# A change to a kernel

A Trainium2 kernel in raw Bass. Each change is traced through the code before it is run; then its result is given, and at the end why.

## The inputs

From the reference program:

~~~python
kernel_name = 'mk_prb_d2_jaxref_r8_2f1d19'
~~~

The reference program's inputs, by name, type and shape:

~~~text
L0_attn_x: float32 [8, 512, 128]
L0_attn_Wq: float32 [128, 128]
L0_attn_bq: float32 [128]
L0_attn_Wk: float32 [2, 128, 128]
L0_attn_bk: float32 [2, 128]
L0_attn_Wv: float32 [2, 128, 128]
L0_attn_bv: float32 [2, 128]
L0_attn_Wo: float32 [128, 128]
L0_attn_bo: float32 [128]
L0_attn_ln_g: float32 [128]
L0_attn_ln_b: float32 [128]
L0_ffn_router_w: float32 [8, 128]
L0_ffn_router_b: float32 [8]
L0_ffn_expert_w: float32 [8, 128, 128]
L0_ffn_expert_b: float32 [8, 128]
L1_attn_wq: float32 [128, 128]
L1_attn_wk: float32 [128, 128]
L1_attn_wv: float32 [128, 128]
L1_attn_wgq: float32 [128, 64]
L1_attn_wgk: float32 [128, 64]
L1_attn_wgv: float32 [128, 64]
L1_attn_r_out_w: float32 [64, 128]
L1_attn_gate_local_w: float32 [16, 8]
L1_attn_gate_remote_w: float32 [16, 8]
L1_attn_w_out: float32 [128, 128]
L1_ffn_gate_w: float32 [8, 128]
L1_ffn_w1: float32 [8, 128, 512]
L1_ffn_b1: float32 [8, 512]
L1_ffn_w2: float32 [8, 512, 128]
L1_ffn_b2: float32 [8, 128]
~~~

## The kernel

This version passes the check below. Parts that the changes do not touch are left out, as marked.

~~~python
from contextlib import ExitStack
import concourse.bass as bass
from concourse import mybir
F32 = mybir.dt.float32
BF16 = mybir.dt.bfloat16
I32 = mybir.dt.int32
ALU = mybir.AluOpType
ACT = mybir.ActivationFunctionType
AX = mybir.AxisListType.X
P = 128
EPS = 1e-5
NEG = -1e30
BAD_ROW = 1 << 20
class Chain:
    def __init__(self, eng, sem):
        self.eng, self.sem, self.n = eng, sem, 0
    def after(self, ins):
        ins.then_inc(self.sem, 1)
        self.n += 1
    def sync(self):
        self.eng.wait_ge(self.sem, self.n)
    def link(self, ins):
        self.after(ins)
        self.sync()
    def restart(self):
        self.sync()
        self.eng.sem_clear(self.sem)
        self.n = 0
def build(nc, d, out, sorted0, sorted1, ydram):
    B, S, C = d["L0_attn_x"].shape
    E = d["L0_ffn_router_w"].shape[0]
    F = d["L1_ffn_w1"].shape[2]
    NK = d["L0_attn_Wk"].shape[0]
    LAT = d["L1_attn_wgq"].shape[1]
    H, LH, HD, W, NL = 16, 8, 8, 32, 64
    T = S // P
    NT = B * T
    FC = F // P
    ROW = C + 2
# ... lines 40 to 42 left out
    NB = S // W
    G = 4
    HB = NB // 2
    SCORE = float(HD) ** -0.5
    assert C == P and NK == 2 and B % 2 == 0
    x_v = d["L0_attn_x"].rearrange("b (t p) c -> p (b t) c", p=P)
    out_v = out.rearrange("b (t p) c -> p (b t) c", p=P)
    y_v = ydram.rearrange("(k n p) c -> p k n c", p=P, k=2)
    ctx = ExitStack()
    with ctx:
        def sb(name, shape, dt=F32):
            return ctx.enter_context(nc.sbuf_tensor(name, shape, dt))
        def sem(name):
            return ctx.enter_context(nc.semaphore(name))
# ... lines 57 to 131 left out
        SPACE = 20620
# ... lines 133 to 135 left out
        def start_views(n=0):
            at[0] = n
        def view(n, parts=P, dt=F32):
            a = arena[0:parts, at[0]:at[0] + n]
            at[0] += n
            assert at[0] <= limit[0], at[0]
            return a if dt == F32 else a.bitcast(dt)
        psum = ctx.enter_context(nc.psum_tensor("psum", [P, 8, 512], F32))
# ... lines 144 to 150 left out
        s_chain = sem("s_chain")
# ... lines 152 to 164 left out
        s_root = sem("s_root")
        s_rt = sem("s_rt")
        s_rex = sem("s_rex")
        s_rps = sem("s_rps")
# ... lines 169 to 172 left out
        def alone(eng):
            eng.sem_inc(s_alone, 1)
        def phase_end(eng, n):
            eng.drain().then_inc(s_phase, 1)
            eng.wait_ge(s_phase, 3 * n)
        def xnT(b, lo=0, hi=S):
            return xnT_all[:, b * (W + S) + W + lo:b * (W + S) + W + hi]
# ... lines 180 to 186 left out
        N_W = 15
        def load_list(eng, sem_, pairs):
            for dst, src in pairs:
                eng.dma_start(dst, src).then_inc(sem_, 16)
        def x_loads(sp):
            for b in range(B):
                sp.dma_start(x_all[:, b * T:(b + 1) * T, :], x_v[:, b * T:(b + 1) * T, :]).then_inc(s_x[b], 16)
        def setup_loads(act):
            load_list(act, s_w, [
                (raw[:, 0, :], d["L0_attn_Wq"]),
                (raw[:, 1:3, :], d["L0_attn_Wk"].rearrange("k o c -> o k c")),
                (raw[:, 3:5, :], d["L0_attn_Wv"].rearrange("k o c -> o k c")),
                (raw[:, 5, :], d["L0_attn_Wo"]),
                (raw_r[:, 0, :], d["L0_ffn_router_w"]),
                (raw_r[:, 1, :], d["L1_ffn_gate_w"]),
                (raw_e, d["L0_ffn_expert_w"].rearrange("e o c -> o e c")),
                (raw_b, d["L1_ffn_b1"].rearrange("e (j f) -> (e j) f", f=P)),
                (lng[:, :], d["L0_attn_ln_g"].rearrange("(c o) -> c o", o=1)),
                (lnb[:, :], d["L0_attn_ln_b"].rearrange("(c o) -> c o", o=1)),
                (bo_row[:, :], d["L0_attn_bo"].rearrange("(o c) -> o c", o=1)),
                (brow[:, 0:C], d["L0_attn_bq"].partition_broadcast(3)),
                (brow[:, C:3 * C], d["L0_attn_bk"].rearrange("k c -> (k c)").partition_broadcast(3)),
                (bv_bc[:, :, :], d["L0_attn_bv"].partition_broadcast(P)),
                (rb_bc[:, :], d["L0_ffn_router_b"].partition_broadcast(P))])
        N_W2 = 11
        def late_loads(sp):
            def prefill(dst, sem_):
                v = dst.rearrange("(n p) c -> p n c", p=P)
                sp.dma_start(v, pre_row.unsqueeze(1).to_broadcast([P, dst.shape[0] // P, ROW])).then_inc(sem_, 16)
# ... lines 216 to 257 left out
            def keep(view, pattern, base, mult, fill=0.0, op=ALU.is_ge):
                ch.link(g.affine_select(out=view, in_=view, compare_op=op, fill=fill, base=base, pattern=pattern,
                                        channel_multiplier=mult))
# ... lines 261 to 296 left out
        def setup_pe_bias(pe):
            pe.wait_ge(s_seta, 2)
            pe.wait_ge(s_setv, 4)
            pe.matmul(psum[:, 7, 0:C], lnb[:, 0:1].to_broadcast([C, P]), woT[:, :], start=True, stop=False)
            pe.matmul(psum[:, 7, 0:C], ones_row, bo_row[:, :], start=False, stop=True).then_inc(s_tr, 1)
        def setup_act(act):
            act.wait_ge(s_w, 16 * N_W)
            act.wait_ge(s_tr, 1)
            act.activation(rwT[:, :, :].rearrange("p a e -> p (a e)"), psum[:, 4, 2 * C:2 * C + 2 * E],
                           ACT.Copy).then_inc(s_seta, 1)
            act.activation(woT[:, :], psum[:, 4, C:2 * C], ACT.Copy).then_inc(s_seta, 1)
            act.activation(wog[:, :], psum[:, 4, C:2 * C], ACT.Copy, scale=lng[:, 0:1]).then_inc(s_seta, 1)
            act.activation(b1T[:, :], psum[:, 4, 3 * C:3 * C + E * FC], ACT.Copy).then_inc(s_seta, 1)
            act.wait_ge(s_tr, 2)
            act.activation(weT, psum[:, 5:7, :].rearrange("p a (b c) -> p (a b) c", c=C), ACT.Copy).then_inc(s_seta, 1)
        N_SETA = 5
        def setup_dve(v):
            v.wait_ge(s_tr, 1)
            v.tensor_tensor(wqT[:, :], psum[:, 3, 0:C], ident[:, :], ALU.add).then_inc(s_setv, 1)
            v.tensor_tensor(wkT[:, :].rearrange("p (k c) -> p k c", k=NK),
                            psum[:, 3, C:3 * C].rearrange("p (k c) -> p k c", k=NK),
                            ident[:, :].unsqueeze(1).to_broadcast([P, NK, C]), ALU.add).then_inc(s_setv, 1)
            v.tensor_tensor(wvT[:, 0, :], psum[:, 3, 3 * C:4 * C], ident[:, :], ALU.add).then_inc(s_setv, 1)
            v.tensor_tensor(wvT[:, 1, :], psum[:, 7, 0:C], ident[:, :], ALU.add).then_inc(s_setv, 1)
        def setup_dve_bias(v):
            v.wait_ge(s_tr, 3)
            v.tensor_copy(brow[:, 3 * C:4 * C], psum[0:3, 7, 0:C]).then_inc(s_setv, 1)
        N_SETV = 5
        def biases_pool(g):
            g.wait_ge(s_w, 16 * N_W)
            g.wait_ge(s_setv, N_SETV)
            g.tensor_copy(bparts[:, 0, :], brow).then_inc(s_bp, 1)
            g.wait_ge(s_bp, 1)
            g.tensor_tensor(bres, brow, bparts[:, 0, :], ALU.subtract).then_inc(s_bp, 1)
            g.wait_ge(s_bp, 2)
            g.tensor_copy(bparts[:, 1, :], bres).then_inc(s_bp, 1)
            g.wait_ge(s_bp, 3)
            g.tensor_tensor(bres, bres, bparts[:, 1, :], ALU.subtract).then_inc(s_bp, 1)
            g.wait_ge(s_bp, 4)
            g.tensor_copy(bparts[:, 2, :], bres).then_inc(s_bp, 1)
            g.wait_ge(s_bp, 5)
            for k in range(3):
                g.tensor_scalar(bparts[:, k, :], bparts[:, k, :], ident[0:3, k:k + 1], None, ALU.mult).then_inc(s_bp, 1)
            g.wait_ge(s_bp, 8)
            g.tensor_tensor(bparts[:, 0, :], bparts[:, 0, :], bparts[:, 1, :], ALU.add).then_inc(s_bp, 1)
            g.wait_ge(s_bp, 9)
            g.tensor_tensor(b3[0:3, :], bparts[:, 0, :], bparts[:, 2, :], ALU.add).then_inc(s_bp, 1)
        N_BP = 10
        def layer1_dve(v):
            ch = Chain(v, s_chain)
            v.wait_ge(s_w2, 16 * N_W2)
            v.wait_ge(s_const, 3)
            ch.link(v.tensor_reduce(head_m[:, :], block1[:, :].rearrange("p (g h) -> p h g", g=G), AX, ALU.add))
            ch.after(v.tensor_scalar(head_m[:, :], head_m[:, :], SCORE, None, ALU.mult))
            ch.after(v.tensor_scalar(gk_m[:, :], block1[0:64, :], SCORE, None, ALU.mult))
            ch.after(v.tensor_scalar(wgk[:, :], wgk[:, :], NL / S, None, ALU.mult))
            ch.after(v.tensor_scalar(wgv[:, :], wgv[:, :], NL / S, None, ALU.mult))
            ch.after(v.tensor_scalar(wout[:, :], wout[:, :], 0.5, None, ALU.mult))
            ch.link(v.tensor_tensor(glr[:, :, :], glr[:, :, :], wq1[:, :].unsqueeze(1).to_broadcast([C, 2, C]),
                                    ALU.mult))
            ch.link(v.tensor_reduce(wg16[:, :, :], glr[:, :, :].rearrange("p a (h e) -> p a h e", e=HD), AX,
                                    ALU.add))
            ch.after(v.tensor_copy(wgate[:, :, :, :], wg16[:, :, :].unsqueeze(3).to_broadcast([C, 2, H, HD])))
            ch.restart()
        def batch(bt):
            return bt[0] + bt[1] * 2
        def two_deep(eng, stage):
            stage(eng, None, (0, 0))
            for i in range(B // 2 - 1):
                stage(eng, (0, i), (1, i))
                stage(eng, (1, i), (2, i))
            stage(eng, (B - 2, 0), (B - 1, 0))
            stage(eng, (B - 1, 0), None)
        start_views(8200)
        yl = [view(T * C).rearrange("p (t c) -> p t c", t=T) for _ in range(2)]
        s_yl = [sem(f"s_yl{r}") for r in range(2)]
        s_yu = sem("s_yu")
        s_rn = sem("s_rn")
        NP2 = B // 2
        def flat(a, n):
            return a[:, n:n + 1, :].rearrange("p a c -> p (a c)")
        def norm_dve(v, layer):
            def statistics(i):
                ch = Chain(v, s_chain)
                tiles = [i * 2 * T + t for t in range(2 * T)]
                if layer:
                    for t, n in enumerate(tiles):
                        if t % T == 0:
                            v.wait_ge(s_yl[t // T], 16 * (i + 1))
                        xt = flat(x_all, n)
                        ch.after(v.scalar_tensor_tensor(out=xt, in0=yl[t // T][:, t % T, :],
                                                        scalar=gate[:, 0, n:n + 1], in1=xt,
                                                        op0=ALU.mult, op1=ALU.add))
                    ch.sync()
                    v.sem_inc(s_yu, 2)
                for t, n in enumerate(tiles):
                    if not layer and t % T == 0:
                        v.wait_ge(s_x[n // T], 16)
                    ch.after(v.bn_stats(flat(st_all, n), flat(x_all, n)))
                ch.sync()
                me, qe, mo, qo = (st_all[:, i * 2 * T:(i + 1) * 2 * T, k] for k in (1, 2, 4, 5))
                m, rs, q = (a[:, i * 2 * T:(i + 1) * 2 * T] for a in (mean, rstd, nq))
                ch.after(v.tensor_tensor(m, me, mo, ALU.add))
                ch.after(v.tensor_tensor(rs, me, mo, ALU.subtract))
                ch.link(v.tensor_tensor(q, qe, qo, ALU.add))
                ch.link(v.tensor_tensor(rs, rs, rs, ALU.mult))
                ch.link(v.scalar_tensor_tensor(out=rs, in0=rs, scalar=C / 4.0, in1=q, op0=ALU.mult, op1=ALU.add))
                v.tensor_scalar(rs, rs, 1.0 / C, EPS, ALU.mult, ALU.add).then_inc(s_stat, 1)
                ch.restart()
            def rows(i):
                ch = Chain(v, s_chain)
                m, rs = (a[:, i * 2 * T:(i + 1) * 2 * T] for a in (mean, rstd))
                v.wait_ge(s_root, NP2 * layer + i + 1)
                alone(v)
                ch.link(v.reciprocal(rs, rs))
                ch.link(v.scalar_tensor_tensor(out=m, in0=m, scalar=-0.5, in1=rs, op0=ALU.mult, op1=ALU.mult))
                for b in (2 * i, 2 * i + 1):
                    for t in range(T):
                        n = b * T + t
                        ins = v.tensor_scalar(xr_all[:, n, 0:C], flat(x_all, n), rstd[:, n:n + 1], mean[:, n:n + 1],
                                              ALU.mult, ALU.add)
                    ins.then_inc(s_xn, 1)
                ch.restart()
            statistics(0)
            for i in range(1, NP2):
                statistics(i)
                rows(i - 1)
                if i == 2 and not layer:
                    setup_dve(v)
            rows(NP2 - 1)
            if not layer:
                setup_dve_bias(v)
            v.wait_ge(s_lg, B * (layer + 1))
            src = psum[:, 2, 0:NT * E].rearrange("p (t e) -> p t e", t=NT)
            if layer:
                v.tensor_copy(lg[:, :, :], src).then_inc(s_lgu, 1)
            else:
                v.tensor_tensor(lg[:, :, :], src, rb_bc[:, :].unsqueeze(1).to_broadcast([P, NT, E]),
                                ALU.add).then_inc(s_lgu, 1)
        def norm_pe(pe, layer):
            def stage(pe, prev, cur):
                if cur:
                    b = batch(cur)
                    k = b + B * layer
                    pe.wait_ge(s_xn, k + 1)
                    if k >= 2:
                        pe.wait_ge(s_xT, k - 1)
                    for t in range(T):
                        mm = pe.transpose(psum[:, b % 2, t * P:(t + 1) * P], xr_all[:, b * T + t, 0:C], ident[:, :])
                    mm.then_inc(s_tp, 1)
                if prev:
                    b = batch(prev)
                    pe.wait_ge(s_xT, b + (B * layer + 1))
                    for t in range(T):
                        mm = pe.matmul(psum[:, 2, b * (T * E) + t * E:b * (T * E) + (t + 1) * E],
                                       xnT(b, t * P, (t + 1) * P), rwT[:, layer, :], start=True, stop=True)
                    mm.then_inc(s_lg, 1)
            two_deep(pe, stage)
        def norm_act(act, layer):
            def root(i):
                rs = rstd[:, i * 2 * T:(i + 1) * 2 * T]
                act.wait_ge(s_stat, i + (NP2 * layer + 1))
                act.activation(rs, rs, ACT.Sqrt).then_inc(s_root, 1)
            def channels(i):
                for b in (2 * i, 2 * i + 1):
                    act.wait_ge(s_tp, B * layer + b + 1)
                    act.activation(xnT(b), psum[:, b % 2, :], ACT.Copy).then_inc(s_xT, 1)
            root(0)
            root(1)
            if not layer:
                setup_act(act)
            for i in range(NP2):
                if i + 2 < NP2:
                    root(i + 2)
                channels(i)
        def bc_e(a):
            return a.unsqueeze(2).to_broadcast([P, NT, E])
        def routing_dve(v, layer):
            ch = Chain(v, s_chain)
            nt = NT1 if layer else NT0
# ... lines 477 to 479 left out
            ch.sync()
            v.engine_nop().then_inc(s_rt, 1)
            def first_of(dst, src, peak):
                ch.link(v.tensor_tensor(rc[:, :, :], src, bc_e(peak), ALU.is_equal))
                ch.link(v.tensor_tensor(rc[:, :, :], rc[:, :, :],
                                        desc[:, :].unsqueeze(1).to_broadcast([P, NT, E]), ALU.mult))
                ch.link(v.tensor_reduce(tie[:, :], rc[:, :, :], AX, ALU.max))
                ch.link(v.tensor_tensor(dst, rc[:, :, :], bc_e(tie[:, :]), ALU.is_equal))
            first_of(m1[:, :, :], lg[:, :, :], top[:, :])
            mask = m1
            if layer:
                ch.link(v.tensor_scalar(rd[:, :, :], m1[:, :, :], NEG, None, ALU.mult))
                ch.link(v.tensor_tensor(rd[:, :, :], rd[:, :, :], lg[:, :, :], ALU.add))
                ch.link(v.tensor_reduce(top[:, :], rd[:, :, :], AX, ALU.max))
                first_of(m2[:, :, :], rd[:, :, :], top[:, :])
                ch.link(v.tensor_tensor(mb[:, :, :], m1[:, :, :], m2[:, :, :], ALU.add))
            else:
                ch.link(v.tensor_copy(mb[:, :, :], mask[:, :, :]))
            v.engine_nop().then_inc(s_rt, 1)
            v.wait_ge(s_rex, layer + 1)
            ch.link(v.tensor_reduce(den[:, :], ex[:, :, :], AX, ALU.add))
# ... lines 501 to 518 left out
            ch.link(v.tensor_tensor(rd[:, :, :], rd[:, :, :], before, ALU.add))
            v.engine_nop().then_inc(s_rt, 1)
            c3 = cmp_[:, 0:E * NT].rearrange("p (e t) -> p e t", e=E)
            ch.link(v.tensor_tensor(c3, cnt[:, :].unsqueeze(2).to_broadcast([P, E, NT]),
# ... lines 523 to 525 left out
            ch.link(v.tensor_copy(src2[:, :], cnt[:, :]))
            step = 1
            while step < E:
                ch.after(v.tensor_copy(dst2[:, 0:step], src2[:, 0:step]))
                ch.link(v.tensor_tensor(dst2[:, step:E], src2[:, step:E], src2[:, 0:E - step], ALU.add))
                src2, dst2 = dst2, src2
                step *= 2
            ch.link(v.tensor_tensor(dst2[:, :], src2[:, :], cnt[:, :], ALU.subtract))
            ch.link(v.tensor_scalar(dst2[:, :], dst2[:, :], float(P), None, ALU.mult))
            ch.link(v.tensor_tensor(rd[:, :, :], rd[:, :, :], dst2[:, :].unsqueeze(1).to_broadcast([P, NT, E]),
                                    ALU.add))
            for c, m in ((0, m1), (1, m2))[:layer + 1]:
                ch.link(v.tensor_tensor(rc[:, :, :], rd[:, :, :], m[:, :, :], ALU.mult))
                ch.link(v.tensor_reduce(slotf[:, :], rc[:, :, :], AX, ALU.add))
                ch.link(v.tensor_copy(slot[:, c, :], slotf[:, :]))
            c4 = cmp_[:, 0:nt * E].rearrange("p (k e) -> p k e", e=E)
            ch.link(v.tensor_tensor(c4, kidx[:, 0:nt].unsqueeze(2).to_broadcast([P, nt, E]),
                                    src2[:, :].unsqueeze(1).to_broadcast([P, nt, E]), ALU.is_ge))
            ch.link(v.tensor_reduce(kexp[:, 0:nt], c4, AX, ALU.add))
            ch.link(v.tensor_scalar(expert[:, layer, 0:nt], kexp[:, 0:nt], float(E - 1), None, ALU.min))
            ch.restart()
            v.engine_nop().then_inc(s_slot, 1)
        def routing_act(act, layer):
            act.wait_ge(s_rt, 3 * layer + 1)
            act.activation(ex[:, :, :], ra[:, :, :], ACT.Exp).then_inc(s_rex, 1)
        def routing_pe(pe, layer):
            pe.wait_ge(s_rt, 3 * layer + 2)
            m = mb[:, :, :].rearrange("p t e -> p (t e)")
            pe.matmul(psum[:, 6, 0:NT * E], lower[:, :], m, start=True, stop=True)
            pe.matmul(psum[:, 7, 0:NT * E], onesb[:, 0:P], m, start=True, stop=True).then_inc(s_rps, 1)
        def scatter_pool(g, layer, choice, dst):
            g.wait_ge(s_slot, layer + 1)
            g.wait_ge(s_xn, B * (layer + 1))
            g.wait_ge(s_pre[layer], 16)
            for t in range(NT):
                if layer:
                    g.wait_ge(c_sxr, choice * NT + t + 1)
                g.indirect_dma_start(out=dst, out_offset=bass.IndirectOffsetOnAxis(ap=slot[:, choice, t:t + 1], axis=0),
                                     in_=xr_all[:, t, :], in_offset=None, bounds_check=dst.shape[0] - 1,
                                     oob_is_err=False).then_inc(s_sc, 16)
        NKN = T * NK * H
        NQN = T * H
        NN = NKN + NQN
        NG = C + 1
        limit[0] = SPACE + E * F
        start_views()
        a_uk = view(B * 2 * S)
        a_zqs = view(B * S)
        a_nn = view(B * NN)
        both = at[0]
        a_uq = [view(S) for _ in range(2)]
        a_tk = [view(2 * S) for _ in range(2)]
        a_sq = [view(S) for _ in range(2)]
        a_k2 = view(2 * S)
        assert at[0] - both <= 6600
        start_views(both)
        a_kh = [view(2 * S).rearrange("p (t k c) -> p t k c", t=T, k=NK) for _ in range(2)]
        a_G = view(2 * NG).rearrange("p (k c) -> p k c", k=NK)
        a_GT = view(2 * C).rearrange("p (k c) -> p k c", k=NK)
        a_s = view(2 * C).rearrange("p (k c) -> p k c", k=NK)
        a_bd = view(C)
        a_on = view(S).rearrange("p (t c) -> p t c", t=T)
        a_oT = view(S)
        a_w = view(S)
        g_y = view(4 * C).rearrange("p (j c) -> p j c", j=4)
        g_xT = view(4 * P)
        a_o = [view(S).rearrange("p (t c) -> p t c", t=T) for _ in range(2)]
        assert at[0] - both <= 6600
        start_views(both + 6600)
        g_x = [view(4 * ROW).rearrange("p (j c) -> p j c", j=4) for _ in range(2)]
        g_w = [view(8 * C).rearrange("p (j a c) -> p j a c", j=4, a=2) for _ in range(2)]
        limit[0] = SPACE
        small = [cmp_[:, k:k + n] for k, n in ((0, NKN), (NKN, NQN), (NKN + NQN, NQN), (NKN + 2 * NQN, T),
                                               (NKN + 2 * NQN + T, T), (NKN + 2 * NQN + 2 * T, T))]
        a_kn, a_rq, a_ve, a_rl, a_nb = small[0], small[1:3], small[3], small[4], small[5]
        (a_q, a_tqr, a_uqr, a_zqr, a_sqr, a_nsq, a_nsu, a_k, a_tkr, a_ukr, a_k2r, a_red, a_root, b_all) = (
            sem(n) for n in ("a_q a_tqr a_uqr a_zqr a_sqr a_nsq a_nsu a_k a_tkr a_ukr a_k2r a_red a_root "
                             "b_all").split())
        (b_kh, b_g, b_gs, b_gt, b_gts, b_st, b_bd, b_out, b_ve, b_sq, b_rl, b_on, b_oTp, b_oTs, b_wo, b_w, b_xu) = (
# ... lines 605 to 612 left out
        NGR = NT0 // 4
        assert NGR == B + 2
        def group_loads(sp):
            sp.wait_ge(s_w2, 16 * N_W2)
            sp.wait_ge(s_seta, N_SETA)
            sp.wait_ge(s_sc, 16 * NT)
            for grp in range(NGR):
                group_load(sp, grp)
# ... lines 621 to 633 left out
        def before(grp):
            return (grp[0] - 1, grp[1]) if grp[0] else None
        def uses(bt):
            return bt[1] + bt[0] // 2
        def group_pe_transposes(pe, grp):
            r = grp[0] % 2
            pe.wait_ge(g_ld[r], (uses(grp) + 1) * 16)
            alone(pe)
            for j in range(4):
                mm = pe.transpose(psum[:, 1, j * P:(j + 1) * P], g_x[r][:, j, 0:C], ident[:, :])
            mm.then_inc(g_xTp, 1)
        def group_pe_products(pe, grp):
            r = grp[0] % 2
            pe.wait_ge(g_wl[r], (uses(grp) + 1) * 64)
            alone(pe)
            pe.wait_ge(g_xTr, batch(grp) + 1)
            alone(pe)
            pe.wait_ge(g_yr, batch(grp) + 1)
            alone(pe)
            for j in range(4):
                mm = pe.matmul(psum[:, 3, j * C:(j + 1) * C], g_xT[:, j * P:(j + 1) * P], g_w[r][:, j, 0, :], start=True,
                               stop=True)
            mm.then_inc(g_yp, 1)
        def group_act(act, grp):
            act.wait_ge(g_xTp, batch(grp) + 1)
            act.activation(g_xT, psum[:, 1, :], ACT.Copy).then_inc(g_xTr, 1)
        def group_numbers(v, grp):
            r = grp[0] % 2
            v.wait_ge(g_ld[r], (uses(grp) + 1) * 16)
            alone(v)
            if grp[0] >= 2:
                v.wait_ge(g_sc[r], uses(grp) * 64)
                alone(v)
            v.tensor_copy(g_id[r][:, :].unsqueeze(2), g_x[r][:, :, C + 1:C + 2].bitcast(I32)).then_inc(g_idr, 1)
        def group_results(v, grp):
            r = grp[0] % 2
            v.wait_ge(g_yp, batch(grp) + 1)
            alone(v)
            last = (grp[0] - 1, grp[1])
            if grp[0] >= 1:
                v.wait_ge(g_sc[1 - r], (uses(last) + 1) * 64)
                alone(v)
            v.tensor_tensor(g_y, psum[:, 3, :].rearrange("p (j c) -> p j c", j=4), g_w[r][:, :, 1, :],
                            ALU.add).then_inc(g_yr, 1)
        def group_pool(g, grp):
            r = grp[0] % 2
            g.wait_ge(g_idr, batch(grp) + 1)
            alone(g)
            g.wait_ge(g_yr, batch(grp) + 2)
            alone(g)
            for j in range(4):
                g.indirect_dma_start(out=ydram, out_offset=bass.IndirectOffsetOnAxis(
                    ap=g_id[r][:, j:j + 1], axis=0), in_=g_y[:, j, :], in_offset=None,
                    bounds_check=ydram.shape[0] - 1, oob_is_err=False).then_inc(g_sc[r], 16)
        def feat_pe(pe, prev, cur):
            if cur:
                b, r = batch(cur), cur[0] % 2
                pe.wait_ge(a_uqr, b + 1)
                pe.matmul(psum[:, r, :], b3[:, 0:C], onesb[:, :], start=True, stop=False)
                pe.matmul(psum[:, r, :], wqT[:, :], xnT(b), start=False, stop=True).then_inc(a_q, 1)
                pe.wait_ge(a_ukr, b + 1)
                for t in range(T):
                    o = psum[:, 2 + 2 * r + t // 2, (t % 2) * 2 * C:(t % 2 + 1) * 2 * C]
                    pe.matmul(o, onesb[:, 0:P], b3[:, C:3 * C], start=True, stop=False)
                    mm = pe.matmul(o, xnT(b, t * P, (t + 1) * P), wkT[:, :], start=False, stop=True)
                mm.then_inc(a_k, 1)
            if prev:
                b, r = batch(prev), prev[0] % 2
                pe.wait_ge(a_sqr, b + 1)
                pe.wait_ge(a_nsu, b + 1)
                for t in range(T):
                    mm = pe.matmul(psum[:, 6 + r, t * H:(t + 1) * H], a_sq[r][:, t * P:(t + 1) * P],
                                   block1[:, :], start=True, stop=True)
                mm.then_inc(a_nsq, 1)
        def keys_psum(r):
            return psum[:, 2 + 2 * r:4 + 2 * r, :].rearrange("p a c -> p (a c)")
        def feat_act(act, prev, cur):
            if cur:
                b, r = batch(cur), cur[0] % 2
                act.wait_ge(a_q, b + 1)
                act.wait_ge(a_zqr, b + 1)
                act.activation(a_uq[r], psum[:, r, :], ACT.Tanh, scale=0.5).then_inc(a_tqr, 1)
                act.wait_ge(a_k, b + 1)
                act.wait_ge(a_ukr, b + 1)
                act.activation(a_tk[r], keys_psum(r), ACT.Tanh, scale=0.5).then_inc(a_tkr, 1)
            if prev:
                b = batch(prev)
                act.wait_ge(a_ukr, b + 3)
                act.wait_ge(a_red, b + 1)
                act.activation(a_k2, a_uk[:, bass.ds(b * 2 * S, 2 * S)], ACT.Square, bias=1.0).then_inc(a_k2r, 1)
            if cur:
                b, r = batch(cur), cur[0] % 2
                act.wait_ge(a_uqr, b + 3)
                act.wait_ge(a_nsq, b)
                act.activation(a_sq[r], a_uq[r], ACT.Square, bias=1.0).then_inc(a_sqr, 1)
        def feat_dve(v, prev, cur):
            if cur:
                b, r = batch(cur), cur[0] % 2
                v.wait_ge(a_tqr, b + 1)
                v.scalar_tensor_tensor(out=a_uq[r], in0=a_uq[r], scalar=1.0, in1=psum[:, r, :], op0=ALU.add,
                                       op1=ALU.mult).then_inc(a_uqr, 1)
                v.wait_ge(a_uqr, b + 3)
                v.tensor_scalar(a_zqs[:, bass.ds(b * S, S)], a_uq[r], 1.0, None, ALU.add).then_inc(a_zqr, 1)
                v.wait_ge(a_tkr, b + 1)
                v.scalar_tensor_tensor(out=a_uk[:, bass.ds(b * 2 * S, 2 * S)], in0=a_tk[r], scalar=1.0,
                                       in1=keys_psum(r), op0=ALU.add, op1=ALU.mult).then_inc(a_ukr, 1)
            if prev:
                b, r = batch(prev), prev[0] % 2
# ... lines 742 to 746 left out
        def roots_act(act):
            act.wait_ge(a_red, 1 + B)
            act.wait_ge(a_nsu, 2 + B)
            act.activation(a_nn, a_nn, ACT.Sqrt).then_inc(a_root, 1)
        def roots_dve(v):
            v.wait_ge(a_root, 1)
            v.tensor_scalar(a_nn, a_nn, 2e-6, None, ALU.add).then_inc(a_root, 1)
            v.wait_ge(a_root, 2)
            v.wait_ge(a_zqr, 2 + B)
            v.wait_ge(a_sqr, B)
            v.sem_inc(b_all, 1)
# ... lines 758 to 839 left out
        def state_dve(v, three, two, one, grp):
# ... lines 841 to 873 left out
            if two:
# ... lines 875 to 884 left out
                ch.sync()
                v.tensor_scalar(a_ve[:, :], mv4[:, :, 1], EPS, None, ALU.add).then_inc(b_ve, 1)
            alone(v)
            ch.restart()
# ... lines 889 to 891 left out
        def state_pool(g, three, two, one, grp):
            if three:
                b = batch(three)
                g.wait_ge(b_w, b + 2)
                alone(g)
                xb = x_all[:, bass.ds(b * T, T), :]
                g.tensor_tensor(xb, xb, a_w.rearrange("p (t c) -> p t c", t=T), ALU.add).then_inc(b_xu, 1)
            if before(grp):
                group_pool(g, before(grp))
        def states(eng, stage):
            stage(eng, None, None, (0, 0), (0, 0))
            stage(eng, None, (0, 0), (1, 0), (1, 0))
            for i in range(B // 2 - 1):
                stage(eng, (0, i), (1, i), (2, i), (2, i))
                stage(eng, (1, i), (2, i), (3, i), (3, i))
            stage(eng, (B - 2, 0), (B - 1, 0), None, (B, 0))
            stage(eng, (B - 1, 0), None, None, (B + 1, 0))
        start_views()
        RING = 8
# ... lines 911 to 921 left out
        def steps(eng, lead, lag, step):
            for k in range(-lead, RING):
                step(k, 0, k)
            with eng.Fori(1, NT1 // RING - 1) as i:
                for r in range(RING):
                    step(i * RING + r, i, r)
            for k in range(NT1 - RING, NT1 + lag):
                step(k, NT1 // RING - 1, k - (NT1 - RING))
        def tile(k, i, r, off):
            if isinstance(k, int) and not 0 <= k + off < NT1U:
                return None
            r += off
            return k + off, i + r // RING, r % RING
        def expert_of(eng, k):
            return eng.value_load(expert[0:1, 1, bass.ds(k, 1)], min_val=0, max_val=E - 1)
        def ffn_sp(sp):
            sv = sorted1.rearrange("(n p) c -> p n c", p=P)
            def step(k, i, r):
                t = tile(k, i, r, -2)
                if t:
                    n, u, rr = t
                    e = expert_of(sp, n)
                    if not (isinstance(n, int) and n < 4):
                        sp.wait_ge(f_hp, n - 3)
                        alone(sp)
# ... lines 947 to 949 left out
                if t:
                    n, u, rr = t
                    if not (isinstance(u, int) and u == 0):
                        sp.wait_ge(f_xTp, n - (RING - 1))
                        alone(sp)
# ... lines 955 to 959 left out
        def ffn_pe(pe):
            def step(k, i, r):
# ... lines 962 to 976 left out
                if t:
                    n, u, rr = t
                    e = expert_of(pe, n)
                    pe.wait_ge(f_hTr, n + 1)
                    if not (isinstance(n, int) and n < 2):
                        pe.wait_ge(f_yr, n - 1)
                    for j in range(FC):
# ... lines 984 to 1006 left out
        def ffn_dve(v):
            def step(k, i, r):
                t = tile(k, i, r, 1)
                if t:
                    n, u, rr = t
                    v.wait_ge(f_ld[rr], (u + 1) * 16)
                    if not (isinstance(u, int) and u == 0):
                        v.wait_ge(f_sc[rr], u * 16)
                    v.tensor_copy(f_id[rr][:, :], f_x[rr][:, C + 1:C + 2].bitcast(I32)).then_inc(f_idr, 1)
                t = tile(k, i, r, -2)
                if t:
                    n, u, rr = t
                    e = expert_of(v, n)
                    v.wait_ge(f_yp, n + 1)
                    if not (isinstance(u, int) and u == 0):
                        v.wait_ge(f_sc[rr], u * 16)
                    v.tensor_tensor(f_y[rr], psum[:, 6 + rr % 2, 0:C],
# ... lines 1024 to 1026 left out
        def ffn_pool(g):
            def step(k, i, r):
                t = tile(k, i, r, 0)
                if t:
                    n, u, rr = t
                    g.wait_ge(f_idr, n + 1)
                    alone(g)
                    g.wait_ge(f_yr, n + 1)
                    alone(g)
                    g.indirect_dma_start(out=ydram, out_offset=bass.IndirectOffsetOnAxis(
                        ap=f_id[rr][:, :], axis=0), in_=f_y[rr], in_offset=None,
                        bounds_check=ydram.shape[0] - 1, oob_is_err=False).then_inc(f_sc[rr], 16)
            steps(g, 0, 0, step)
        def y0_loads(sp):
            for r in range(2):
                sp.wait_ge(g_sc[r], 64 * (NGR // 2))
            for b in range(B):
                if b >= 2:
                    sp.wait_ge(s_yu, b - 1)
                sp.dma_start(yl[b % 2], y_v[:, 0, b * T:(b + 1) * T, :]).then_inc(s_yl[b % 2], 16)
        start_views()
        W2 = 2 * W
        XP = W + S
        NP_ = NB // 2
# ... lines 1051 to 1071 left out
        U = 12
        def pair(u):
            return [u // 4 * HB + order[u % 4 * 2 + k] for k in range(2)]
        ACC = ["S0", "V1", "S1", "GQ", "S2", "S3", "GV", "S4", "S5", "remo", "S6", "out", "gl", "S7", "gr", "S8",
               "loc0", "Q", "S9", "K", "S10", "V0", "S11", "loc1"]
        PT = ["T10", "T11", "T0", "GK", "T1", "T2", "remT"] + [f"T{u}" for u in range(3, U - 2)]
        PROJ = ("Q", "K", "V0")
        TAIL = ("T10", "T11", "remT", "remo", "out")
# ... lines 1080 to 1104 left out
        def acc(name, bt):
            k = ACC.index(name) % 4
            return psum[:, k, :], c_rdy[k], c_free[k], acc_uses[name, bt[0]] + bt[1] * (2 * len(ACC) // 4)
        def pt_bank(name, bt):
            k = PT.index(name) % 2
            return psum[:, 4 + k, :], c_prdy[k], c_pfree[k], pt_uses[name, bt[0]] + bt[1] * len(PT)
        def o_bank(u, bt):
            return psum[:, 6 + u % 2, :], c_ordy[u % 2], c_ofree[u % 2], batch(bt) * 6 + (u // 2 + 1)
# ... lines 1113 to 1134 left out
        def unit_at(s, lag, prev, cur):
            return (s - lag, cur) if s >= lag else (U + s - lag, prev)
        def attn1_pe(pe, prev, cur, nxt):
            def begin(bank):
                o, rdy, free, n = bank
                pe.wait_ge(free, n)
                return o, rdy
            def project(name, bt):
# ... lines 1143 to 1149 left out
                if name[0] == "V":
                    for j in range(NP_ // 2):
                        first = W * (int(name[1]) * HB + order[2 * j])
                        mm = pe.matmul(o[:, j * C:(j + 1) * C], xnT(b, first - W, first - W + 2 * W2), wv1[:, :],
                                       start=True, stop=True)
                elif name == "GV":
                    mm = pe.matmul(o[:, 0:LAT], c_xp.rearrange("p b n -> p (b n)"), wgv[:, :], start=True,
                                   stop=True)
                elif name == "GK":
                    mm = pe.matmul(o[0:LAT, 0:NL], wgk[:, :], c_xp[:, 0, :], start=True, stop=True)
                elif name == "GQ":
                    mm = pe.matmul(o[0:LAT, :], wgq[:, :], xT, start=True, stop=True)
                else:
# ... lines 1163 to 1188 left out
            def transposes(u, bt):
                if not bt:
                    return
                pe.wait_ge(c_pr, batch(bt) * U + (u + 1))
                o, rdy = begin(pt_bank(f"T{u}", bt))
                for j in range(4):
                    mm = pe.transpose(o[:, j * P:(j + 1) * P], c_p[u % 3][:, j * P:(j + 1) * P], ident[:, :])
                mm.then_inc(rdy, 1)
# ... lines 1197 to 1214 left out
            def local_out(hf):
                pe.wait_ge(c_zr, batch(cur) * 8 + (4 * hf + 4))
                o, rdy = begin(acc(f"loc{hf}", cur))
                for j in range(HB):
                    mm = pe.matmul(o[:, order[j] * W:(order[j] + 1) * W], c_z[hf][:, j, :, :].rearrange("p g c -> p (g c)"),
                                   pick[:, :], start=True, stop=True)
                mm.then_inc(rdy, 1)
            def tail(name):
                if not prev:
                    return
                if name == "remT":
# ... lines 1226 to 1228 left out
                    for t in range(T):
                        mm = pe.transpose(o[0:LAT, t * P:(t + 1) * P], c_rem[:, t, :], ident[:, :])
                elif name == "remo":
                    pe.wait_ge(c_rTr, batch(prev) + 1)
                    o, rdy = begin(acc("remo", prev))
# ... lines 1234 to 1240 left out
                mm.then_inc(rdy, 1)
            if not cur and not prev:
                for name in PROJ:
                    project(name, nxt)
                return
            for s in range(U):
# ... lines 1247 to 1250 left out
                if s in (4, 5, 6):
                    tail({4: "remT", 5: "remo", 6: "out"}[s])
                if s == 8 and cur:
                    local_out(0)
                if s == 11 and cur:
                    local_out(1)
                for at_step, name, bt in ((0, "V1", cur), (1, "GQ", cur), (2, "GK", cur), (3, "GV", cur),
# ... lines 1258 to 1261 left out
        def attn1_act(act, prev, cur, nxt):
            def bank(x):
                o, rdy, free, n = x
                act.wait_ge(rdy, n)
                return o, free
            def queries(heads):
                o, free = bank(acc("Q", nxt))
                for h in heads:
                    ins = act.activation(c_q[:, :, h, :], o.rearrange("p (n q) -> p n q", n=NB), ACT.Copy,
                                         scale=head_m[:, h:h + 1])
                if G - 1 in heads:
                    ins.then_inc(free, 1)
            def keys(groups):
                o, free = bank(acc("K", nxt))
                for g in groups:
                    ins = act.activation(c_kz[:, g, W:XP], o, ACT.Copy, scale=row_m[:, g:g + 1])
                if G - 1 in groups:
                    ins.then_inc(free, 1)
                    act.wait_ge(free, acc("K", nxt)[3] + 1)
                    act.sem_inc(c_qr, 1)
            def gates(name, dst):
                o, free = bank(acc(name, cur))
                act.activation(dst, o, ACT.Tanh, scale=0.5).then_inc(free, 1)
                if name == "gr":
                    act.wait_ge(free, acc("gr", cur)[3] + 1)
                    act.sem_inc(c_tr_, 1)
            def window_values(hf, bt):
                o, free = bank(acc(f"V{hf}", bt))
                ov = o.rearrange("p (j g e) -> p j g e", j=4, g=G)
                for bb in range(2):
                    row = slice(64 * bb, 64 * bb + 64)
                    ins = act.activation(c_v[row, 4 * hf:4 * hf + 4, :, bb, 0:W], ov[row, :, :, :], ACT.Copy)
                ins.then_inc(free, 1)
                act.wait_ge(free, acc(f"V{hf}", bt)[3] + 1)
                act.sem_inc(c_vr[hf], 1)
            def latent_queries():
                o, free = bank(acc("GQ", cur))
                act.activation(c_gq[0:LAT, :], o[0:LAT, :], ACT.Copy).then_inc(free, 1)
                act.wait_ge(free, acc("GQ", cur)[3] + 1)
                act.sem_inc(c_gqr, 1)
            def latent_values():
                o, free = bank(acc("GV", cur))
                ov = o[:, 0:LAT].rearrange("p (j b e) -> p j b e", j=LH // 2, b=2)
                for bb in range(2):
                    row = slice(64 * bb, 64 * bb + 64)
                    ins = act.activation(c_gv[row, :, bb, 0:HD], ov[row, :, bb, :], ACT.Copy)
                ins.then_inc(free, 1)
                act.wait_ge(free, acc("GV", cur)[3] + 1)
                act.sem_inc(c_vr[2], 1)
            def tail():
                o, free = bank(pt_bank("remT", prev))
                act.activation(c_rT, o[0:LAT, :], ACT.Copy).then_inc(free, 1)
                act.wait_ge(free, pt_bank("remT", prev)[3] + 1)
                act.sem_inc(c_rTr, 1)
            if not cur and not prev:
                queries(range(G))
                keys(range(G))
                window_values(0, nxt)
                return
            for s in range(U):
# ... lines 1322 to 1325 left out
                if bt:
# ... lines 1327 to 1329 left out
                    act.sem_inc(c_pTr, 1)
                if s == 4 and prev:
                    tail()
                if cur:
# ... lines 1334 to 1353 left out
        def attn1_dve(v, prev, cur, nxt):
            ch = Chain(v, s_chain)
            def bank(x):
                o, rdy, free, n = x
                v.wait_ge(rdy, n)
                return o, free
            def pooled():
                ch.link(v.tensor_reduce(c_xp[:, 0, :], xnT(batch(cur)).rearrange("p (n e) -> p n e", n=NL), AX,
                                        ALU.add))
                v.tensor_copy(c_xp[:, 1, :], c_xp[:, 0, :]).then_inc(c_xpr, 1)
            def latent_keys():
                o, free = bank(pt_bank("GK", cur))
                v.tensor_tensor(c_gk[0:LAT, :, :], o[0:LAT, 0:NL].unsqueeze(1).to_broadcast([LAT, LH, NL]),
                                gk_m[:, 0:LH].unsqueeze(2).to_broadcast([LAT, LH, NL]), ALU.mult).then_inc(free, 1)
                v.wait_ge(free, pt_bank("GK", cur)[3] + 1)
                v.sem_inc(c_gkr, 1)
            def joined():
                o, free = bank(acc("remo", prev))
                v.scalar_tensor_tensor(out=c_cb, in0=c_tr, scalar=1.0, in1=o, op0=ALU.add,
                                       op1=ALU.mult).then_inc(free, 1)
                v.wait_ge(free, acc("remo", prev)[3] + 1)
                v.tensor_tensor(c_cb, c_cb, c_lg, ALU.add).then_inc(c_cbr, 1)
            def onto_stream():
                o, free = bank(acc("out", prev))
                xb = x_all[:, bass.ds(batch(prev) * T, T), :]
                v.tensor_tensor(xb, xb, o.rearrange("p (t c) -> p t c", t=T), ALU.add).then_inc(free, 1)
# ... lines 1380 to 1399 left out
            def gated(hf, bt):
                if hf == 0:
                    v.wait_ge(c_tr_, batch(bt) + 1)
                o, free = bank(acc(f"loc{hf}", bt))
                h2 = slice(hf * S // 2, (hf + 1) * S // 2)
                v.scalar_tensor_tensor(out=c_lg[:, h2], in0=c_tl[:, h2], scalar=1.0,
                                       in1=o[:, 0:S // 2], op0=ALU.add, op1=ALU.mult).then_inc(free, 1)
                v.wait_ge(free, acc(f"loc{hf}", bt)[3] + 1)
            if not cur and not prev:
                return
            for s in range(U):
# ... lines 1411 to 1420 left out
                if prev:
# ... lines 1422 to 1425 left out
                    if s == 7:
                        onto_stream()
                if s == 9 and cur:
                    gated(0, cur)
                normalise(*unit_at(s, 3, prev, cur))
                if s == 2 and prev:
                    v.sem_inc(c_remr, 1)
                if cur:
# ... lines 1434 to 1438 left out
            ch.restart()
        def attn1(eng, stage):
            stage(eng, None, None, (0, 0))
            stage(eng, None, (0, 0), (1, 0))
            for i in range(B // 2 - 1):
                stage(eng, (0, i), (1, i), (2, i))
                stage(eng, (1, i), (2, i), (3, i))
            stage(eng, (B - 2, 0), (B - 1, 0), None)
            stage(eng, (B - 1, 0), None, None)
        s_ids = sem("s_ids")
        def ids1(g):
            g.wait_ge(s_sc, 16 * NT * 2)
            g.iota(xr_all[:, :, C + 1:C + 2].bitcast(I32), pattern=[[P, NT], [0, 1]], base=NT * P,
                   channel_multiplier=1).then_inc(s_ids, 1)
            g.wait_ge(s_ids, 1)
        start_views()
        Z = 4
# ... lines 1456 to 1463 left out
            def load(b):
                for k in range(2):
                    sp.dma_start(z_y[b % Z][:, k, :, :], y_v[:, k, b * T:(b + 1) * T, :]).then_inc(z_ld[b % Z], 16)
# ... lines 1467 to 1474 left out
        def last_act(act):
            with act.Fori(0, B // Z) as i:
                for r in range(Z):
                    b = i * Z + r
                    act.wait_ge(z_ld[r], (i + 1) * 32)
                    for t in range(T):
                        ins = act.activation(z_y[r][:, 0, t, :], z_y[r][:, 0, t, :], ACT.Copy,
                                             scale=gate[:, 0, bass.ds(b * T + t, 1)])
                    ins.then_inc(z_s, 1)
# ... lines 1484 to 1495 left out
                    v.wait_ge(z_s, b + 1)
                    alone(v)
                    ch.sync()
                    xb = x_all[:, bass.ds(b * T, T), :]
                    v.tensor_tensor(xb, xb, z_y[r][:, 0, :, :], ALU.add).then_inc(z_x, 1)
                    ch.restart()
        block = ctx.enter_context(nc.Block())
        @block.sync
        def _(sp):
            x_loads(sp)
            late_loads(sp)
            group_loads(sp)
            sp.wait_ge(s_phase, 3)
            sp.wait_ge(b_xu, 1 + B)
            y0_loads(sp)
            sp.dma_start(w1, d["L1_ffn_w1"].rearrange("e h f -> h e f")).then_inc(s_w3, 16)
            sp.wait_ge(s_phase, 9)
            sp.wait_ge(s_sc, 16 * NT * 3)
            sp.wait_ge(s_w3, 48)
            ffn_sp(sp)
            last_sp(sp)
        @block.gpsimd
        def _(g):
            setup_pool(g)
            biases_pool(g)
            scatter_pool(g, 0, 0, sorted0)
            states(g, state_pool)
            group_pool(g, (B + 1, 0))
            attn1_init(g)
            scatter_pool(g, 1, 0, sorted1)
            ids1(g)
            scatter_pool(g, 1, 1, sorted1)
            ffn_pool(g)
        @block.scalar
        def _(act):
            setup_loads(act)
            norm_act(act, 0)
            routing_act(act, 0)
            two_deep(act, feat_act)
            roots_act(act)
            states(act, state_act)
            phase_end(act, 1)
            norm_act(act, 1)
            phase_end(act, 2)
            routing_act(act, 1)
            act.wait_ge(c_init, 1)
            attn1(act, attn1_act)
            phase_end(act, 3)
            ffn_act(act)
            last_act(act)
        @block.vector
        def _(v):
            for s, n in [(a_uqr, 2), (a_zqr, 2), (a_ukr, 2),
                         (a_nsu, 2), (a_nsq, 1), (a_red, 1), (b_w, 1), (b_xu, 1), (g_yr, 1)] + [
                    (q, 1) for q in c_free + c_pfree + c_ofree]:
                v.sem_inc(s, n)
            norm_dve(v, 0)
            routing_dve(v, 0)
            two_deep(v, feat_dve)
            layer1_dve(v)
            roots_dve(v)
            states(v, state_dve)
            group_results(v, (B + 1, 0))
            phase_end(v, 1)
            v.wait_ge(s_sc, 16 * NT)
            v.wait_ge(b_xu, 1 + B)
            norm_dve(v, 1)
            phase_end(v, 2)
            routing_dve(v, 1)
            v.wait_ge(c_init, 1)
            attn1(v, attn1_dve)
            phase_end(v, 3)
            v.wait_ge(s_w3, 48)
            ffn_dve(v)
            last_dve(v)
        @block.tensor
        def _(pe):
            setup_pe(pe)
            pe.wait_ge(s_seta, 1)
            norm_pe(pe, 0)
            setup_pe_bias(pe)
            pe.wait_ge(s_const, 3)
            pe.wait_ge(s_seta, N_SETA)
            pe.wait_ge(s_setv, N_SETV)
            routing_pe(pe, 0)
            pe.wait_ge(s_bp, N_BP)
            pe.wait_ge(s_lgu, 1)
            two_deep(pe, feat_pe)
            pe.wait_ge(s_w2, 16 * N_W2)
            states(pe, state_pe)
            group_pe_products(pe, (B + 1, 0))
            phase_end(pe, 1)
            norm_pe(pe, 1)
            phase_end(pe, 2)
            routing_pe(pe, 1)
            pe.wait_ge(c_init, 1)
            attn1(pe, attn1_pe)
            phase_end(pe, 3)
            pe.wait_ge(s_w3, 48)
            ffn_pe(pe)
_INS = ["L0_attn_x", "L0_attn_Wq", "L0_attn_bq", "L0_attn_Wk", "L0_attn_bk", "L0_attn_Wv", "L0_attn_bv",
        "L0_attn_Wo", "L0_attn_bo", "L0_attn_ln_g", "L0_attn_ln_b", "L0_ffn_router_w", "L0_ffn_router_b",
        "L0_ffn_expert_w", "L0_ffn_expert_b", "L1_attn_wq", "L1_attn_wk", "L1_attn_wv", "L1_attn_wgq",
        "L1_attn_wgk", "L1_attn_wgv", "L1_attn_r_out_w", "L1_attn_gate_local_w", "L1_attn_gate_remote_w",
        "L1_attn_w_out", "L1_ffn_gate_w", "L1_ffn_w1", "L1_ffn_b1", "L1_ffn_w2", "L1_ffn_b2"]
def kernel(**inputs):
    import numpy as np
    import concourse.bacc as bacc
    from concourse.bass_utils import run_bass_kernel_spmd
    nc = bacc.Bacc("TRN2", target_bir_lowering=False, num_devices=1)
    arrays, d = {}, {}
    for name in _INS:
        a = np.ascontiguousarray(inputs[name])
        arrays[f"in_{name}_dram"] = a
        d[name] = nc.dram_tensor(f"in_{name}_dram", a.shape, mybir.dt.from_np(a.dtype), kind="ExternalInput").ap()
    shape = inputs["L0_attn_x"].shape
    rows = shape[0] * shape[1]
    experts = inputs["L0_ffn_router_w"].shape[0]
    out = nc.dram_tensor("out_0_dram", shape, F32, kind="ExternalOutput").ap()
    sorted0 = nc.dram_tensor("sorted0", (rows + experts * P, shape[2] + 2), F32, kind="Internal").ap()
    sorted1 = nc.dram_tensor("sorted1", (2 * rows + experts * P, shape[2] + 2), F32, kind="Internal").ap()
    ydram = nc.dram_tensor("ydram", (2 * rows, shape[2]), F32, kind="Internal").ap()
    build(nc, d, out, sorted0, sorted1, ydram)
    r = run_bass_kernel_spmd(nc, [arrays], core_ids=[0])
    return r.results[0]["out_0_dram"]
~~~

## The check

Each version is built for the chip and then run in the instruction-level simulator with its race detector on. The run must end, and the outputs must be finite and agree with the reference within bounds. A version can fail by a data race, a semaphore race, a deadlock, NaN or inf, wrong values, a read of memory that it has not written, or a refusal by the build. The simulator fills memory that was never written with NaN and refuses most reads of bytes that still belong to an earlier tile.

## Change 1, to the kernel above

~~~diff
--- before.py
+++ after.py
@@ -360,9 +360,11 @@
             ch.restart()
         def batch(bt):
             return bt[0] + bt[1] * 2
-        def two_deep(eng, stage):
+        def two_deep(eng, stage, middle=None):
             stage(eng, None, (0, 0))
             for i in range(B // 2 - 1):
+                if middle and i == 1:
+                    middle(eng, 0)
                 stage(eng, (0, i), (1, i))
                 stage(eng, (1, i), (2, i))
             stage(eng, (B - 2, 0), (B - 1, 0))
@@ -560,6 +562,8 @@
             for t in range(NT):
                 if layer:
                     g.wait_ge(c_sxr, choice * NT + t + 1)
+                elif t < 2 * B:
+                    g.wait_ge(a_zqr, 2 + B // 2 + t // 4)
                 g.indirect_dma_start(out=dst, out_offset=bass.IndirectOffsetOnAxis(ap=slot[:, choice, t:t + 1], axis=0),
                                      in_=xr_all[:, t, :], in_offset=None, bounds_check=dst.shape[0] - 1,
                                      oob_is_err=False).then_inc(s_sc, 16)
@@ -701,6 +705,8 @@
                 b, r = batch(prev), prev[0] % 2
                 pe.wait_ge(a_sqr, b + 1)
                 pe.wait_ge(a_nsu, b + 1)
+                if b == 2:
+                    pe.wait_ge(s_rt, 3)
                 for t in range(T):
                     mm = pe.matmul(psum[:, 6 + r, t * H:(t + 1) * H], a_sq[r][:, t * P:(t + 1) * P],
                                    block1[:, :], start=True, stop=True)
@@ -1530,8 +1536,7 @@
         def _(act):
             setup_loads(act)
             norm_act(act, 0)
-            routing_act(act, 0)
-            two_deep(act, feat_act)
+            two_deep(act, feat_act, routing_act)
             roots_act(act)
             states(act, state_act)
             phase_end(act, 1)
@@ -1550,8 +1555,7 @@
                     (q, 1) for q in c_free + c_pfree + c_ofree]:
                 v.sem_inc(s, n)
             norm_dve(v, 0)
-            routing_dve(v, 0)
-            two_deep(v, feat_dve)
+            two_deep(v, feat_dve, routing_dve)
             layer1_dve(v)
             roots_dve(v)
             states(v, state_dve)
@@ -1577,10 +1581,9 @@
             pe.wait_ge(s_const, 3)
             pe.wait_ge(s_seta, N_SETA)
             pe.wait_ge(s_setv, N_SETV)
-            routing_pe(pe, 0)
             pe.wait_ge(s_bp, N_BP)
             pe.wait_ge(s_lgu, 1)
-            two_deep(pe, feat_pe)
+            two_deep(pe, feat_pe, routing_pe)
             pe.wait_ge(s_w2, 16 * N_W2)
             states(pe, state_pe)
             group_pe_products(pe, (B + 1, 0))
~~~

### Trace

1. Hunks, in the diff's order.
   - `two_deep` gains `middle`, called as `middle(eng, 0)` before the first stage of trip `i == 1`.
   - `scatter_pool` at layer 0 gains a wait on `a_zqr` for `t < 2 * B`.
   - `feat_pe` gains `pe.wait_ge(s_rt, 3)` at `b == 2`, before products into bank 6.
   - The scalar, vector and tensor blocks drop `routing_*(…, 0)` before the feature phase and pass it as `middle`. This touches banks 6 and 7, `s_rt`, `s_rex`, `s_rps`, `s_slot`, `s_chain`.

2. Shapes. `bank 0..1` transposes fill 512 columns with T*P, so T = 4. `NGR = NT0 // 4` equals B + 2, and B is even. `statistics` calls `setup_dve` only when `i == 2`, with `i < B // 2`, so the passing code needs B at least 6. Does `i == 1` occur in `range(B // 2 - 1)`? For B = 6 the range is 0, 1, so it does, once. On all three engines `middle` falls after stage ((1,0),(2,0)), that is prev 1 and cur 2, and before ((0,1),(1,1)), prev 2 and cur 3. `norm_pe` calls `two_deep(pe, stage)`, so its `middle` is None. The three routing functions take (engine, layer), which matches the call.

3. Can the stage before the middle finish without the next one?
   - PE, cur 2: `a_uqr` >= 3 is the initial 2 plus batch 0; `a_ukr` likewise. Prev 1: `a_sqr` >= 2 comes from ACT's stage with cur 1; `a_nsu` >= 2 is preloaded.
   - ACT, cur 2: `a_q` and `a_k` >= 3 from PE, `a_zqr` >= 3 is 2 plus batch 0. Prev 1: `a_ukr` >= 4 is batches 0 and 1, and `a_red` >= 2 needs batch 0. Then `a_uqr` >= 5 is DVE's cur 2, and `a_nsq` >= 2 is PE's prev 1.
   - DVE, cur 2: `a_tqr` and `a_tkr` >= 3 from ACT. Its prev lines are left out.
   No printed wait reaches into the next stage.

4. Routing handshake at the middle. DVE posts `s_rt` 1; ACT waits for 1 and posts `s_rex` 1; DVE posts `s_rt` 2; PE waits for 2, runs two matmuls and posts `s_rps`; DVE posts `s_rt` 3. PE then enters the stage with cur 3 and prev 2 and waits for `s_rt` 3, having already issued the routing matmuls. Could that wait close a cycle? DVE needs only `s_rex` and `s_rps` to reach 3 by the printed lines, and both come earlier in ACT's and PE's order. No cycle. At layer 1 the values wanted are 3*1+1 and 3*1+2, so the count is still three per layer.

5. Bank 6 and 7 before routing. PE wrote bank 6 for batch 0 and bank 7 for batch 1. Might routing's matmuls overwrite bank 7 while batch 1's result is still read? `feat_act` is printed and reads banks 0 to 5 only, so the reader is in `feat_dve`'s left-out prev lines, which precede `routing_dve` in DVE's order. `routing_pe` waits `s_rt` 2, raised by an `engine_nop` on DVE after linked instructions. The Trainium skill's PSUM page calls VectorE's queue strict FIFO, and the code already leans on this: `rows` signals only on the last `tensor_scalar` of four. The read is finished when the nop signals.

6. Bank 6 and 7 after routing. `feat_pe` prev 2 writes bank 6. `a_nsu` >= 3 only shows that batch 0 was read, so without more it could land on the routing counts. The added `wait_ge(s_rt, 3)` stands in front; the third nop comes after `rd` has had `before` added, and `cnt` is already an operand in the next printed line. Lines 501 to 518 are left out. Batch 3 in bank 7 follows in PE order. The cur 3 matmuls issued ahead of the wait use banks 1, 4 and 5, untouched by routing. This closes on both banks.

7. Banks at the start of the feature phase, now that routing no longer comes first. Batch 0 writes bank 0 and banks 2 and 3. Bank 0 held transposes, released by `s_xT` waits up to B in `norm_pe`. Bank 2 held router logits read by DVE into `lg`; `pe.wait_ge(s_lgu, 1)` stays. Banks 3 to 7 of the setup are covered by `s_seta` 5 and `s_setv` 5, still waited before `two_deep`. `b3` is covered by `s_bp` 10. `s_const` >= 3 also stays ahead of `lower` and `onesb`.

8. SBUF lifetimes. `lg` is written at the end of `norm_dve` and now has to live through three feature stages. Its allocation is in left-out lines, as are those of `ra`, `ex`, `rd` and `mb`. What is shown to alias is `small`, the slices of `cmp_`: `a_kn`, `a_rq`, `a_ve`, `a_rl`, `a_nb`. None is used in the printed feature lines; `a_ve` appears in `state_dve`, after routing. Feature outputs printed are `a_uk`, `a_zqs`, `a_uq`, `a_sq`, `a_tk`, `a_k2`, `a_nn`, all `view` pieces. No printed overlap.

9. `s_chain`. `rows` ends with `restart`, so the value is 0 when feature stages begin; printed `feat_dve` has no Chain. `routing_dve` opens one at 0, restarts, and then `layer1_dve` opens at 0 again. Every wait and clear is DVE's own.

10. Scatter throttle. For B = 6, t runs to 11 under the condition, waits go from 5 to 7 and the total is 8. In general the largest wanted is 2 + B/2 + B/2 - 1 = B + 1, below 2 + B. Its increments come from DVE alone and it is never cleared in printed code. Does any feature stage need a scatter? `s_sc` is awaited by SP's `group_loads` and later phases; `layer1_dve` needs `s_w2` and `s_const`, not the scatter. Pool waits forward only, and the remaining DMAs run freely. `slot` is still covered by `s_slot` 1.

11. Table contents: Exp now runs between Tanh calls on ACT; the ScalarE skill page lists tanh within `exp_and_others`, and a load is placed by the compiler otherwise, so results are the same.

12. Weighing. The riskiest new access is `feat_pe`'s batch 2 product into bank 6 against DVE's reading of the routing counts; `pe.wait_ge(s_rt, 3)` closes it. Residual doubt lies with unprinted allocations of the routing tiles. The forecast is that the version runs to its end with right values.

Verdict before the run: it passes the check (chance of passing: 84 in 100).

### Result

The version passed the check. It also gave the right result on a Trainium2 chip.

## Why change 1 passed

A near version failed with a data race:

~~~text
PsumBankConflict: PSUM bank conflict (core 0): DVE READ(psum) and the earlier PE WRITE(psum) both use PSUM bank 6, partitions 0-31, and nothing orders them: the earlier instruction is PE instruction #137 and engine DVE is only synchronized with PE instructions through #123.
Prior Instruction I-8396 :  PE Matmult out=[dt.float32@psum_set+3120:[[4096, 128], [1, 16]]] in=[dt.float32@block1_set:[[16, 128], [1, 16]], dt.float32@arena_set+17280:[[24716, 128], [1, 128]]] start_tensor_calc=True stop_tensor_calc=True tile_size=(128, 128) tile_position=(0, 0)  update:S[a_nsq]++1
[cut]
~~~

From that version to this one:

~~~diff
--- before.py
+++ after.py
@@ -706,4 +706,6 @@
                 pe.wait_ge(a_sqr, b + 1)
                 pe.wait_ge(a_nsu, b + 1)
+                if b == 2:
+                    pe.wait_ge(s_rt, 3)
                 for t in range(T):
                     mm = pe.matmul(psum[:, 6 + r, t * H:(t + 1) * H], a_sq[r][:, t * P:(t + 1) * P],
~~~

The easiest place to break is PSUM bank 6. With `routing_pe` now inside `two_deep`, PE writes the counts there with `pe.matmul(psum[:, 6, 0:NT * E], ...)` and in the next stage writes batch 2's sums to `psum[:, 6 + r, ...]` with r = 0.

The older waits do not cover this. `a_sqr` >= 3 follows DVE's stage with cur 2, before `routing_dve`. `a_nsu` >= 3 is 2 preloaded plus batch 0. Before the change, batch 0's `a_sqr` needed an `a_uqr` increment that DVE issued after `routing_dve`, so DVE's own order protected the bank.

`pe.wait_ge(s_rt, 3)` now holds PE until DVE's third routing signal. The near version lacks only that wait. Its message names a PE write at psum+3120 = 6*512 + 48, which is t = 3 of bank 6, updating `a_nsq`, against a DVE read ordered only through PE #123. Ten feature matmuls for batch 3 plus four products make 14, and 123 + 14 = 137, so #123 is likely the second routing matmul and the read likely that of the counts. The rule, from the message and the PSUM page, is that two engines may not use one bank and quadrant unordered. The near version on a chip: not run.

The trace in hindsight. Step 6 decided it: it found that `a_nsu` >= 3 shows only batch 0 as read, and closed bank 6 with `s_rt` 3. The near version's message confirms that hazard.

Step 3 is false in "`a_nsq` >= 2 is PE's prev 1". The count starts at 1 and PE adds one per batch, so 2 is reached by PE's prev 0. The conclusion that no printed wait reaches the next stage still holds. Step 2 misnames a caller: the loop in `norm_dve` calls `setup_dve`, not `statistics`, and the bound on B is unchanged. Step 4 says "by the printed lines" of the wait on `s_rps`, but no printed line waits on it; that wait must be in lines left out.

Steps 5, 6 and 8 leaned on left-out lines: the DVE reads of the squares, lines 501 to 518 before the third nop, and the allocations of `lg`, `ra`, `ex`, `rd` and `mb`. The pass under the race detector settles these for the schedule it ran, and the chip run gave right results.

To carry over. When a block that uses a PSUM bank is moved into the middle of a pipeline that shares the bank, recount every preloaded wait at the first later write, since it may show only a read from before the moved block.
